# A change to a kernel

A Trainium2 kernel in raw Bass. Each change is traced through the code before it is run; then its result is given, and at the end why.

## The inputs

From the reference program:

~~~python
kernel_name = 'mk_adj_resnorm_d4_adj_r2_f8d417'
~~~

The reference program's inputs, by name, type and shape:

~~~text
x: float32 [4096, 128]
adj: float32 [4096, 4096]
L0_gnn_x2: float32 [4096, 128]
L0_gnn_eps1: float32 [1]
L0_gnn_eps2: float32 [1]
L0_gnn_W1: float32 [3, 128, 128]
L0_gnn_b1: float32 [3, 128]
L0_gnn_W2: float32 [3, 128, 128]
L0_gnn_b2: float32 [3, 128]
L0_gnn_Wm: float32 [128, 256]
L0_gnn_bm: float32 [128]
L1_gnn_W: float32 [128, 128]
L1_gnn_a: float32 [256, 1]
L2_gnn_W: float32 [128, 128]
L2_gnn_a: float32 [256]
L3_gnn_weight: float32 [128, 128]
L3_gnn_bias: float32 [128]
~~~

## The kernel

This version passes the check below. Parts that the changes do not touch are left out, as marked.

~~~python
import concourse.bass as bass
from concourse import mybir
from concourse.alu_op_type import AluOpType as ALU
from contextlib import ExitStack
import math
F32 = mybir.dt.float32
F32R = mybir.dt.float32r
U8 = mybir.dt.uint8
ACT = mybir.ActivationFunctionType
AX = mybir.AxisListType
P = 128
D = 128
N = 4096
BLOCK = 1024
BLOCKS = N // BLOCK
TILES = N // P
SUB = BLOCK // P
STREAM = BLOCKS * TILES
HALF = 512
RING = 4
SLOTS3 = 16
READY3 = TILES - SUB
SETUP_D = 15
ROOTS = (1, 1, 3, 2)
LN_EPS = 1e-5
MIN_NORM = 1e-15
MAX_NORM = 1.0 - 1e-5
CLIP = 1.0 - 2.0 ** -23
ATANH_MAX = 0.5 * (math.log1p(MAX_NORM) - math.log1p(-MAX_NORM))
class Chain:
    def __init__(self, eng, sem, per=0):
        self.eng, self.sem, self.per, self.n, self.blk = eng, sem, per, 0, 0
    def block(self, blk):
        self.blk, self.n = blk, 0
    def step(self, ins):
        ins.then_inc(self.sem, 1)
        self.n += 1
        self.eng.wait_ge(self.sem, self.blk * self.per + self.n)
    def end(self):
        assert self.n == self.per, (self.n, self.per)
def pipelined(eng, stream, epilogue, chain=None, before=None, tail=True):
    for jt in range(TILES):
        stream(0, jt)
        if before and jt < READY3:
            for step in range(jt * TILES // READY3, (jt + 1) * TILES // READY3):
                before(step)
    with eng.Fori(1, BLOCKS) as blk:
        if chain:
            chain.block(blk - 1)
        for jt in range(TILES):
            stream(blk, jt)
            epilogue(blk - 1, jt)
        if chain:
            chain.end()
    if chain:
        chain.block(BLOCKS - 1)
    if tail:
        for step in range(TILES):
            epilogue(BLOCKS - 1, step)
def build(nc, adj, x, x2, wmlp, bmlp, eps, bm, gw, gwt, glast, ga, hwt, hw, hbias, hbcol, ident_in, out):
    ctx = ExitStack()
    with ctx:
        def sb(name, shape, dt=F32):
            return ctx.enter_context(nc.sbuf_tensor(name, shape, dt))
        def sem(name):
            return ctx.enter_context(nc.semaphore(name))
        def sems(name, n=RING):
            return [sem(f"{name}{i}") for i in range(n)]
        xn = sb("xn", [P, N])
        x_head = sb("x_head", [P, N], F32R)
        x_rest = sb("x_rest", [P, N], F32R)
# ... lines 72 to 82 left out
        xT = sb("xT", [P, BLOCK])
        rows = sb("rows", [P, BLOCK])
        tmp = sb("tmp", [P, BLOCK])
        stats = sb("stats", [P, SUB, 6])
        mv = sb("mv", [P, SUB, 2])
# ... lines 88 to 122 left out
        ps = [ctx.enter_context(nc.psum_tensor(f"ps{i}", [P, HALF], F32)) for i in range(8)]
        mask_dram = nc.dram_tensor("mask_scratch", [STREAM * P, BLOCK], U8).ap()
# ... lines 125 to 152 left out
        rden_ready2 = sem("rden_ready2")
        final_rows = sem("final_rows")
        x_ready = [sem(f"x_ready_{k}") for k in range(4)]
        x_kept = [sem(f"x_kept_{k}") for k in range(3)]
        turned = {k: sem(f"turned_{k}") for k in (0, 1, 2)}
# ... lines 158 to 180 left out
        fin_d = sem("fin_d")
        fin_a = sem("fin_a")
        stored = sem("stored")
        block = ctx.enter_context(nc.Block())
        def col(buf, blk, it, n=1):
            return buf[:, bass.ds(blk * BLOCK + it * P, n * P)]
        CONSTS = [(wmlp_s, wmlp), (bmlp_s, bmlp), (eps_s, eps), (bm_s, bm), (gw_s, gw), (gwt_s, gwt),
# ... lines 188 to 190 left out
        def _(sp):
            def tile_rows(buf, t):
                return buf[bass.ds(t * P, P), :]
            def stream(load, between=lambda: None):
                for r in range(RING):
                    load(r, r, True)
# ... lines 197 to 200 left out
            def load_x(c):
                w = slice(c * BLOCK, (c + 1) * BLOCK)
                sp.dma_start(xn[:, w], x[:, w]).then_inc(x_in[c], 16)
                sp.dma_start(grow[:, w], x2[:, w]).then_inc(x_in[c], 16)
            def load0(t, r, first):
# ... lines 206 to 211 left out
            for t in range(TILES):
# ... lines 213 to 215 left out
                if t == SUB - 1:
                    for dst, src in CONSTS:
                        sp.dma_start(dst[:, 0:src.shape[1]], src).then_inc(consts_in, 16)
                if t == 2 * SUB - RING:
                    load_x(2)
# ... lines 221 to 231 left out
            def load_mask(k, t, r, first):
# ... lines 233 to 236 left out
                sp.dma_start(mask[:, r, :], tile_rows(mask_dram, t)).then_inc(tile_in[k][r], 16)
            stream(lambda t, r, first: load_mask(1, t, r, first))
            for r in range(RING):
                sp.wait_ge(tile_in[1][r], 16 * (STREAM // RING))
# ... lines 241 to 246 left out
            def load3(t, s):
                sp.dma_start(slot3(s), tile_rows(adj, t)).then_inc(tile3_in[s], 16)
            def load3_early():
                for s in range(2 * RING):
                    load3(s, s)
            stream(lambda t, r, first: load_mask(2, t, r, first), load3_early)
            for r in range(RING):
                sp.wait_ge(used[2], (r + 1) * TILES)
# ... lines 255 to 262 left out
            for blk in range(BLOCKS):
                sp.wait_ge(x_ready[3], blk + 1)
                sp.dma_start(out[:, blk * BLOCK:(blk + 1) * BLOCK], xn[:, blk * BLOCK:(blk + 1) * BLOCK]).then_inc(stored, 16)
            sp.wait_ge(stored, 16 * BLOCKS)
        @block.scalar
        def _(act):
            def split_head(k, blk, jt):
                r = jt % RING
                if k == 3:
                    src = slot3(jt % SLOTS3)
                    act.wait_ge(tile3_in[jt % SLOTS3], (blk * (TILES // SLOTS3) + jt // SLOTS3 + 1) * 16)
                else:
                    src = ring[:, r, :]
                    act.wait_ge(tile_in[k][r], (blk * (TILES // RING) + jt // RING + 1) * 16)
                if not (isinstance(blk, int) and blk == 0 and jt < RING):
                    act.wait_ge(multiplied[k], blk * TILES + jt - (RING - 1))
                nc.scalar.activation(head[:, r, :], src, ACT.Copy).then_inc(heads[k], 1)
            def turn_copy(k, blk):
                for h in range(2):
                    act.wait_ge(turned[k], blk * 2 + h + 1)
                    if k == 0:
                        nc.scalar.activation(xT[:, h * HALF:(h + 1) * HALF], ps[4 + h][:, :], ACT.Copy,
                                             accum_out=xsum[:, bass.ds(blk * 2 + h, 1)]).then_inc(xT_ready[k], 1)
                    else:
                        nc.scalar.activation(xT[:, h * HALF:(h + 1) * HALF], ps[4 + h][:, :],
                                             ACT.Copy).then_inc(xT_ready[k], 1)
# ... lines 289 to 293 left out
            def split_x(c):
                w = slice(c * BLOCK, (c + 1) * BLOCK)
                act.wait_ge(x_in[c], 32)
                nc.scalar.activation(x_head[:, w], xn[:, w], ACT.Copy).then_inc(split_h, 1)
                nc.scalar.activation(x2_head[:, w], grow[:, w], ACT.Copy).then_inc(split_h, 1)
            def stream0(blk, jt):
# ... lines 300 to 322 left out
                    keep_s1(0, blk)
            pipelined(act, stream0, epilogue0)
            def attention_tables(k):
                act.wait_ge(top_d[k], 3)
                nc.scalar.activation(Fj[:, :], s2[:, :], ACT.Exp, bias=small[:, 6:7], scale=0.2).then_inc(top_a[k], 1)
                nc.scalar.activation(Hj[:, :], s2[:, :], ACT.Exp, bias=small[:, 5:6], scale=0.8).then_inc(top_a[k], 1)
                for b in range(BLOCKS):
                    act.wait_ge(top_d[k], 4 + b)
                    nc.scalar.activation(grow[:, b * BLOCK:(b + 1) * BLOCK], grow[:, b * BLOCK:(b + 1) * BLOCK],
                                         ACT.Exp, scale=-0.8).then_inc(g_ready[k], 1)
            attention_tables(1)
            def square_sums(src, place, junk):
                for it in range(SUB):
                    last = nc.scalar.activation(squares[:, junk, it * P:(it + 1) * P], src[:, it * P:(it + 1) * P], ACT.Square,
                                                accum_out=sc[:, place, it:it + 1])
                return last
            def evacuate(k, blk):
                act.wait_ge(multiplied[k], (blk + 1) * TILES)
                for h in range(2):
                    nc.scalar.activation(hT[:, 0, h * HALF:(h + 1) * HALF], ps[h][:, :], ACT.Copy).then_inc(evac_a[k], 1)
            def apply_norm(k, blk, dst):
                act.wait_ge(norm_ready[k], blk + 1)
                for it in range(SUB):
                    last = nc.scalar.activation(dst(it), rows[:, it * P:(it + 1) * P], ACT.Identity,
                                                bias=nbias[:, it:it + 1], scale=rstd[:, it:it + 1])
                last.then_inc(x_ready[k], 1)
            def keep_rows(k, blk):
                act.wait_ge(x_ready[k], blk + 1)
                nc.scalar.activation(col(xn, blk, 0, SUB), rows[:, :], ACT.Copy).then_inc(x_kept[k], 1)
            def in_place(it):
                return rows[:, it * P:(it + 1) * P]
            def epilogue1(blk, step):
                if step == 2:
                    evacuate(1, blk)
                if step == 5:
                    act.wait_ge(rden_ready, blk + 1)
                    for it in range(SUB):
                        nc.scalar.activation(in_place(it), ps[4 + it // 3][:, (it % 3) * 130:(it % 3) * 130 + D], ACT.Copy,
                                             scale=rden[:, it:it + 1]).then_inc(scaled, 1)
                if step == 8:
                    act.wait_ge(elu_d, blk + 1)
                    nc.scalar.activation(tmp[:, :], tmp[:, :], ACT.Exp).then_inc(elu_a, 1)
                if step == 18:
                    apply_norm(1, blk, in_place)
                if step == 19:
                    keep_rows(1, blk)
                if step == 20:
                    turn_copy(1, blk)
                if step == 22:
                    keep_s1(1, blk)
            pipelined(act, nothing, epilogue1)
            attention_tables(2)
            def epilogue2(blk, step):
                if step == 2:
                    evacuate(2, blk)
                if step == 11:
                    apply_norm(2, blk, in_place)
                if step == 12:
                    keep_rows(2, blk)
                if step == 13:
                    turn_copy(2, blk)
                if step == 14:
                    square_sums(rows, 0, 0).then_inc(hyp_a, 1)
                if step == 15:
                    for b in range(3):
                        n = min(3, SUB - 3 * b)
                        act.wait_ge(scores[2], blk * 3 + b + 1)
                        src = ps[4 + b][:, 0:390].rearrange("p (t c) -> p t c", c=130)
                        nc.scalar.activation(sc[:, 2, 3 * b:3 * b + n], src[:, 0:n, D], ACT.Copy)
                        nc.scalar.activation(tmp[:, 3 * b * P:(3 * b + n) * P].rearrange("p (t c) -> p t c", c=P),
                                             src[:, 0:n, 0:D], ACT.Copy).then_inc(scored_a[2], 1)
                if step == 16:
                    act.wait_ge(scored_a[2], blk * 3 + 3)
                    square_sums(tmp, 1, 1).then_inc(hyp_a, 1)
                if step == 18:
                    act.wait_ge(hyp_d, blk * 6 + 1)
                    nc.scalar.activation(sc[:, 9, :], sc[:, 8, :], ACT.Ln).then_inc(hyp_a, 1)
                if step == 19:
                    act.wait_ge(hyp_d, blk * 6 + 2)
                    nc.scalar.activation(sc[:, 6, :], sc[:, 5, :], ACT.Tanh).then_inc(hyp_a, 1)
                if step == 21:
                    act.wait_ge(hyp_d, blk * 6 + 3)
                    for it in range(SUB):
                        last = nc.scalar.activation(rows[:, it * P:(it + 1) * P], hbias_s[:, :], ACT.Copy, scale=sc[:, 17, it:it + 1])
                    last.then_inc(hyp_a, 1)
                if step == 23:
                    act.wait_ge(hyp_d, blk * 6 + 4)
                    square_sums(tmp, 0, 2).then_inc(hyp_a, 1)
                if step == 25:
                    act.wait_ge(hyp_d, blk * 6 + 5)
                    nc.scalar.activation(sc[:, 9, :], sc[:, 8, :], ACT.Ln).then_inc(hyp_a, 1)
                if step == 27:
                    act.wait_ge(hyp_d, blk * 6 + 6)
                    for it in range(SUB):
                        last = nc.scalar.activation(col(x_head, blk, it), tmp[:, it * P:(it + 1) * P], ACT.Copy,
                                                    scale=sc[:, 16, it:it + 1])
                    last.then_inc(hyp_out_a, 1)
            pipelined(act, nothing, epilogue2, tail=False)
            def epilogue3(blk, step):
                if step == 2:
                    evacuate(3, blk)
                if step == 4:
                    for h in range(2):
                        act.wait_ge(natural[3], blk * 2 + h + 1)
                        nc.scalar.activation(rows[:, h * HALF:(h + 1) * HALF], ps[4 + h][:, :], ACT.Copy).then_inc(rows_read, 1)
                if step == 6:
                    act.wait_ge(rows_read, blk * 2 + 2)
                    square_sums(rows, 0, 0).then_inc(fin_a, 1)
                if step == 9:
                    act.wait_ge(relu_done, blk + 1)
                    square_sums(tmp, 1, 1).then_inc(fin_a, 1)
                if step == 15:
                    act.wait_ge(fin_d, blk + 1)
                    nc.scalar.activation(sc[:, 5, :], sc[:, 4, :], ACT.Tanh).then_inc(fin_a, 1)
                if step == 24:
                    apply_norm(3, blk, lambda it: col(xn, blk, it))
            pipelined(act, lambda blk, jt: split_head(3, blk, jt), epilogue3,
                      before=lambda step: epilogue2(BLOCKS - 1, step))
        @block.gpsimd
        def _(pool):
            nc.gpsimd.memset(ones[:, :], 1.0).then_inc(setup_p, 1)
            nc.gpsimd.memset(diag_ones[:, :], 1).then_inc(setup_p, 1)
            nc.gpsimd.memset(small[:, :], 0.0).then_inc(setup_p, 1)
            nc.gpsimd.memset(halves[:, 0:2 * SUB], 0.5).then_inc(setup_p, 1)
            nc.gpsimd.memset(halves[:, 2 * SUB:], -0.5).then_inc(setup_p, 1)
            nc.gpsimd.memset(gwd[:, :, :], 0.0).then_inc(setup_p, 1)
            pool.wait_ge(consts_in, 16 * len(CONSTS))
# ... lines 450 to 452 left out
            pool.wait_ge(split_r, 2 * BLOCKS)
            nc.gpsimd.tensor_tensor(xn[:, :].rearrange("p (t d) -> p t d", d=D), xn[:, :].rearrange("p (t d) -> p t d", d=D),
                                    bm_s[:, :].unsqueeze(1).broadcast_to([P, TILES, D]), ALU.add).then_inc(bm_added, 1)
            def root(k, blk, n, buf, exponent):
# ... lines 457 to 467 left out
            with pool.Fori(0, BLOCKS) as blk:
                pool.wait_ge(rows_read, blk * 2 + 2)
                nc.gpsimd.tensor_tensor(spare[:, :], halves[:, 0:1], halves[:, 0:1], ALU.mult)
                nc.gpsimd.tensor_scalar(tmp[:, :], rows[:, :], 0.0, None, ALU.max).then_inc(relu_done, 1)
                root(3, blk, 1, sc[:, 0:2, :], two_halves)
                root(3, blk, 2, rstd[:, :], minus_half)
        @block.vector
        def _(dve):
            def rest_of(k, blk, jt):
                r = jt % RING
                first = isinstance(blk, int) and jt < RING
                dve.wait_ge(heads[k], blk * TILES + jt + 1)
                if not first:
                    dve.wait_ge(multiplied[k], blk * TILES + jt - (RING - 1))
                src = slot3(jt % SLOTS3) if k == 3 else ring[:, r, :]
                nc.vector.tensor_tensor(rest[:, r, :], src, head[:, r, :].bitcast(F32),
                                        ALU.subtract).then_inc(rests[k], 1)
                if k == 0:
                    if not first:
                        dve.wait_ge(mask_out[r], (blk * (TILES // RING) + jt // RING) * 16)
                    nc.vector.tensor_scalar(mask[:, r, :], ring[:, r, :], 0.0, None, ALU.is_gt).then_inc(used[k], 1)
            def weigh(k, blk, jt):
# ... lines 490 to 493 left out
                nc.vector.scalar_tensor_tensor(ring[:, r, :], grow[:, bass.ds(blk * BLOCK, BLOCK)], Hj[:, jt:jt + 1],
                                               mask[:, r, :], ALU.max, ALU.mult).then_inc(used[k], 1)
            def row_stats(ch, its=range(SUB)):
                for it in its:
                    last = nc.vector.bn_stats(stats[:, it, :], rows[:, it * P:(it + 1) * P])
                ch.step(last)
            def deviation(k, ch):
                nc.vector.memset(small[:, 14:15], 0.0)
                for it in range(SUB):
                    last = nc.vector.bn_aggr(mv[:, it, :], stats[:, it, :])
                ch.step(last)
                nc.vector.tensor_scalar(rstd[:, :], mv[:, :, 1], LN_EPS, None, ALU.add).then_inc(root_asked[k], 1)
            def norm_bias(k, blk):
                dve.wait_ge(root_done[k], blk * ROOTS[k] + (2 if k == 3 else 1))
                nc.vector.scalar_tensor_tensor(nbias[:, :], mv[:, :, 0], -1.0, rstd[:, :], ALU.mult, ALU.mult).then_inc(norm_ready[k], 1)
            def normalise(k, blk):
                dve.wait_ge(root_done[k], blk + 1)
                for it in range(SUB):
                    r = rows[:, it * P:(it + 1) * P]
                    last = nc.vector.tensor_scalar(r, r, mv[:, it, 0:1], rstd[:, it:it + 1], ALU.subtract, ALU.mult)
                last.then_inc(x_ready[k], 1)
            def keep_rows(k, blk):
                dve.wait_ge(x_ready[k], blk + 1)
                nc.vector.tensor_scalar(col(xn, blk, 0, SUB), rows[:, :], 1.0, None, ALU.mult).then_inc(x_kept[k], 1)
            def keep_s2(k, blk):
                dve.wait_ge(scores[k], blk * 3 + 3)
                nc.vector.tensor_copy(s2[:, bass.ds(blk * SUB, SUB)], ps[4][:, 0:SUB]).then_inc(scored_d[k], 1)
            def split_x(c):
                w = slice(c * BLOCK, (c + 1) * BLOCK)
                dve.wait_ge(split_h, 2 * c + 1)
                nc.vector.tensor_tensor(x_rest[:, w], xn[:, w], x_head[:, w].bitcast(F32), ALU.subtract).then_inc(split_r, 1)
                dve.wait_ge(split_h, 2 * c + 2)
                nc.vector.tensor_tensor(x2_rest[:, w], grow[:, w], x2_head[:, w].bitcast(F32), ALU.subtract).then_inc(split_r, 1)
# ... lines 527 to 554 left out
            def epilogue0(blk, step):
# ... lines 556 to 567 left out
                if 11 <= step < 15:
                    b = step - 11
                    dve.wait_ge(natural[0], blk * 4 + b + 1)
                    ch0.step(nc.vector.tensor_tensor(rows[:, b * 256:(b + 1) * 256], ps[4 + b][:, 0:256], col(xn, blk, 2 * b, 2), ALU.add))
                    row_stats(ch0, (2 * b, 2 * b + 1))
                if step == 15:
                    deviation(0, ch0)
# ... lines 575 to 589 left out
            def attention_top(k):
                dve.wait_ge(scored_d[k - 1], BLOCKS)
                dve.wait_ge(x_kept[k - 1], BLOCKS)
                nc.vector.reduce_max(small[:, 2:3], s2[:, :], AX.X).then_inc(top_d[k], 1)
                dve.wait_ge(top_pe[k], 1)
                nc.vector.reduce_max(small[0:1, 3:4], ps[4][0:1, 0:P], AX.X).then_inc(top_d[k], 1)
                dve.wait_ge(top_pe[k], 2)
                ch = Chain(dve, chain_d[3 + k])
                nc.vector.tensor_copy(small[:, 4:5], ps[5][:, 0:1])
                nc.vector.tensor_scalar(small[:, 6:7], ps[5][:, 0:1], -0.2, None, ALU.mult)
                ch.step(nc.vector.tensor_scalar(small[:, 5:6], ps[5][:, 0:1], -0.8, None, ALU.mult))
                nc.vector.memset(small[:, 14:15], 0.0).then_inc(top_d[k], 1)
                dve.wait_ge(scored_a[k - 1], 2 * BLOCKS)
                for b in range(BLOCKS):
                    nc.vector.tensor_scalar(grow[:, b * BLOCK:(b + 1) * BLOCK], grow[:, b * BLOCK:(b + 1) * BLOCK],
                                            small[:, 4:5], 0.0, ALU.add, ALU.max).then_inc(top_d[k], 1)
                dve.wait_ge(top_a[k], 1)
                for b in range(BLOCKS):
                    xv = xn[:, b * BLOCK:(b + 1) * BLOCK].rearrange("p (t d) -> p t d", d=D)
                    xo = xf[:, b * BLOCK:(b + 1) * BLOCK].rearrange("p (t d) -> p t d", d=D)
                    fv = Fj[:, b * SUB:(b + 1) * SUB].unsqueeze(2)
                    nc.vector.tensor_tensor(xo[:, :, 0:D - 1], xv[:, :, 0:D - 1], fv.broadcast_to([P, SUB, D - 1]), ALU.mult)
                    nc.vector.tensor_copy(xo[:, :, D - 1:D], fv).then_inc(xf_ready[k], 1)
                if k == 1:
                    ch.step(nc.vector.reduce_sum(small[:, 7:8], xsum[:, :], AX.X))
                    nc.vector.tensor_scalar(sqs[:, :], ones[:, :], small[:, 7:8], 1.0 / N, ALU.mult, ALU.mult).then_inc(top_d[k], 1)
                    dve.wait_ge(top_pe[k], 3)
                    nc.vector.tensor_copy(meanwh[:, :], ps[6][:, 0:D]).then_inc(top_d[k], 1)
                dve.wait_ge(top_a[k], 2)
            def denominators(k, blk, done, ch):
                for b in range(3):
                    n = min(3, SUB - 3 * b)
                    dve.wait_ge(natural[k], blk * 3 + b + 1)
                    src = ps[4 + b][:, 0:390].rearrange("p (t c) -> p t c", c=130)[:, 0:n, D]
                    last = nc.vector.tensor_copy(den[:, 3 * b:3 * b + n], src)
                ch.step(last)
                ch.step(nc.vector.tensor_scalar(zero[:, :], den[:, :], 0.0, None, ALU.is_equal))
# ... lines 627 to 637 left out
            def epilogue1(blk, step):
                if step == 4:
                    denominators(1, blk, rden_ready, ch1)
                if step in (6, 7):
                    for it in range(4 * (step - 6), 4 * (step - 5)):
                        dve.wait_ge(scaled, blk * SUB + it + 1)
                        last = nc.vector.scalar_tensor_tensor(rows[:, it * P:(it + 1) * P], meanwh[:, :], zero[:, it:it + 1],
                                                              rows[:, it * P:(it + 1) * P], ALU.mult, ALU.add)
                    ch1.step(last)
                if step == 8:
                    nc.vector.tensor_scalar(tmp[:, :], rows[:, :], 0.0, None, ALU.min).then_inc(elu_d, 1)
                if step == 9:
                    ch1.step(nc.vector.scalar_tensor_tensor(rows[:, :], rows[:, :], 0.0, col(xn, blk, 0, SUB), ALU.max, ALU.add))
                if step == 11:
                    dve.wait_ge(elu_a, blk + 1)
                    ch1.step(nc.vector.scalar_tensor_tensor(rows[:, :], tmp[:, :], -1.0, rows[:, :], ALU.add, ALU.add))
                if 12 <= step < 16:
                    row_stats(ch1, (2 * step - 24, 2 * step - 23))
                if step == 16:
                    deviation(1, ch1)
                if step == 18:
                    norm_bias(1, blk)
                if step == 22:
                    keep_s2(1, blk)
            pipelined(dve, stream1, epilogue1, ch1)
            attention_top(2)
            ch2 = Chain(dve, chain_d[2], 38)
            def artanh_ln(ch, t):
                ch.step(nc.vector.tensor_scalar(sc[:, 10, :], sc[:, t, :], -1.0, 1.0, ALU.mult, ALU.add))
                ch.step(nc.vector.reciprocal(sc[:, 10, :], sc[:, 10, :]))
                ch.step(nc.vector.scalar_tensor_tensor(sc[:, 7, :], sc[:, t, :], 2.0, sc[:, 10, :], ALU.mult, ALU.mult))
                nc.vector.tensor_scalar(sc[:, 8, :], sc[:, 7, :], 1.0, None, ALU.add).then_inc(hyp_d, 1)
            def artanh_rest(ch, o, asked, ln):
                dve.wait_ge(hyp_d, asked)
                ch.step(nc.vector.tensor_scalar(sc[:, 10, :], sc[:, 8, :], -1.0, None, ALU.add))
                ch.step(nc.vector.tensor_scalar(sc[:, 11, :], sc[:, 10, :], 0.0, None, ALU.is_equal))
                ch.step(nc.vector.tensor_tensor(sc[:, 10, :], sc[:, 10, :], sc[:, 11, :], ALU.add))
                ch.step(nc.vector.reciprocal(sc[:, 10, :], sc[:, 10, :]))
                dve.wait_ge(hyp_a, ln)
                ch.step(nc.vector.tensor_tensor(sc[:, 9, :], sc[:, 9, :], sc[:, 11, :], ALU.add))
                ch.step(nc.vector.tensor_tensor(sc[:, 9, :], sc[:, 9, :], sc[:, 10, :], ALU.mult))
                ch.step(nc.vector.scalar_tensor_tensor(sc[:, o, :], sc[:, 7, :], 0.5, sc[:, 9, :], ALU.mult, ALU.mult))
# ... lines 680 to 683 left out
            def epilogue2(blk, step):
                if step == 4:
                    denominators(2, blk, rden_ready2, ch2)
                if 5 <= step < 9:
                    for it in (2 * step - 10, 2 * step - 9):
                        last = nc.vector.scalar_tensor_tensor(rows[:, it * P:(it + 1) * P], nat(it), rden[:, it:it + 1],
                                                              col(xn, blk, it), ALU.mult, ALU.add)
                    last.then_inc(rows_done, 1)
                if 6 <= step < 10:
                    dve.wait_ge(rows_done, blk * 4 + step - 5)
                    row_stats(ch2, (2 * step - 12, 2 * step - 11))
                if step == 10:
                    deviation(2, ch2)
                if step == 11:
                    norm_bias(2, blk)
                if step == 17:
                    dve.wait_ge(hyp_a, blk * 7 + 2)
                    nc.vector.tensor_scalar(sc[:, 3:5, :], sc[:, 0:2, :], MIN_NORM ** 2, None, ALU.max).then_inc(root_asked[2], 1)
                if step == 18:
                    dve.wait_ge(root_done[2], blk * 3 + 2)
                    nc.vector.reciprocal(sc[:, 12, :], sc[:, 3, :])
                    nc.vector.reciprocal(sc[:, 13, :], sc[:, 4, :])
                    ch2.step(nc.vector.tensor_scalar(sc[:, 14, :], sc[:, 3, :], CLIP, None, ALU.min))
                    artanh_ln(ch2, 14)
                if step == 19:
                    artanh_rest(ch2, 15, blk * 6 + 1, blk * 7 + 3)
                    ch2.step(nc.vector.tensor_tensor(sc[:, 12, :], sc[:, 4, :], sc[:, 12, :], ALU.mult))
                    nc.vector.tensor_tensor(sc[:, 5, :], sc[:, 12, :], sc[:, 15, :], ALU.mult).then_inc(hyp_d, 1)
                if step == 21:
                    dve.wait_ge(hyp_a, blk * 7 + 4)
                    ch2.step(nc.vector.scalar_tensor_tensor(sc[:, 6, :], sc[:, 6, :], MAX_NORM, sc[:, 13, :], ALU.min, ALU.mult))
                    ch2.step(nc.vector.tensor_tensor(sc[:, 12, :], sc[:, 6, :], sc[:, 6, :], ALU.mult))
                    nc.vector.tensor_tensor(sc[:, 12, :], sc[:, 12, :], sc[:, 1, :], ALU.mult)
                    ch2.step(nc.vector.scalar_tensor_tensor(sc[:, 13, :], sc[:, 2, :], bconst[:, 1:2], sc[:, 6, :], ALU.mult, ALU.mult))
                    ch2.step(nc.vector.tensor_scalar(sc[:, 14, :], sc[:, 13, :], 2.0, 1.0, ALU.mult, ALU.add))
                    nc.vector.scalar_tensor_tensor(sc[:, 15, :], sc[:, 14, :], bconst[:, 2:3], sc[:, 6, :], ALU.add, ALU.mult)
                    nc.vector.tensor_scalar(sc[:, 17, :], sc[:, 12, :], -1.0, 1.0, ALU.mult, ALU.add)
                    ch2.step(nc.vector.scalar_tensor_tensor(sc[:, 18, :], sc[:, 12, :], bconst[:, 2:3], sc[:, 14, :], ALU.mult, ALU.add))
                    ch2.step(nc.vector.tensor_scalar(sc[:, 18, :], sc[:, 18, :], MIN_NORM, None, ALU.max))
                    ch2.step(nc.vector.reciprocal(sc[:, 18, :], sc[:, 18, :]))
                    nc.vector.tensor_tensor(sc[:, 15, :], sc[:, 15, :], sc[:, 18, :], ALU.mult)
                    nc.vector.scalar_tensor_tensor(sc[:, 17, :], sc[:, 17, :], bconst[:, 1:2], sc[:, 18, :], ALU.mult, ALU.mult).then_inc(hyp_d, 1)
                if step == 22:
                    dve.wait_ge(hyp_d, blk * 6 + 3)
                    dve.wait_ge(hyp_a, blk * 7 + 5)
                if step in (22, 23):
                    for it in range(4 * (step - 22), 4 * (step - 21)):
                        t = tmp[:, it * P:(it + 1) * P]
                        last = nc.vector.scalar_tensor_tensor(t, t, sc[:, 15, it:it + 1], rows[:, it * P:(it + 1) * P], ALU.mult, ALU.add)
                if step == 23:
                    last.then_inc(hyp_d, 1)
                if step == 24:
                    dve.wait_ge(hyp_a, blk * 7 + 6)
                    nc.vector.tensor_scalar(sc[:, 3, :], sc[:, 0, :], MIN_NORM ** 2, None, ALU.max).then_inc(root_asked[2], 1)
                if step == 25:
                    dve.wait_ge(root_done[2], blk * 3 + 3)
                    nc.vector.reciprocal(sc[:, 12, :], sc[:, 3, :])
                    ch2.step(nc.vector.tensor_scalar(sc[:, 14, :], sc[:, 3, :], MAX_NORM, None, ALU.min))
                    artanh_ln(ch2, 14)
                if step == 26:
                    artanh_rest(ch2, 15, blk * 6 + 5, blk * 7 + 7)
                    nc.vector.tensor_tensor(sc[:, 16, :], sc[:, 15, :], sc[:, 12, :], ALU.mult).then_inc(hyp_d, 1)
                if step == 28:
                    dve.wait_ge(hyp_d, blk * 6 + 6)
                    dve.wait_ge(hyp_out_a, blk + 1)
                if step in (28, 29):
                    for it in range(4 * (step - 28), 4 * (step - 27)):
                        last = nc.vector.scalar_tensor_tensor(col(x_rest, blk, it), tmp[:, it * P:(it + 1) * P], sc[:, 16, it:it + 1],
                                                              col(x_head, blk, it).bitcast(F32), ALU.mult, ALU.subtract)
                if step == 29:
                    last.then_inc(hyp_out_d, 1)
            pipelined(dve, stream2, epilogue2, ch2, tail=False)
            ch3 = Chain(dve, chain_d[3], 11)
            def epilogue3(blk, step):
                if step == 12:
                    dve.wait_ge(fin_a, blk * 3 + 2)
                    nc.vector.tensor_scalar(sc[:, 0:2, :], sc[:, 0:2, :], MIN_NORM ** 2, None, ALU.max).then_inc(root_asked[3], 1)
                if step == 14:
                    dve.wait_ge(root_done[3], blk * 2 + 1)
                    ch3.step(nc.vector.reciprocal(sc[:, 3, :], sc[:, 0, :]))
                    ch3.step(nc.vector.scalar_tensor_tensor(sc[:, 2, :], sc[:, 0, :], ATANH_MAX, sc[:, 3, :], ALU.min, ALU.mult))
                    ch3.step(nc.vector.tensor_tensor(sc[:, 4, :], sc[:, 1, :], sc[:, 2, :], ALU.mult))
                    nc.vector.tensor_scalar(sc[:, 4, :], sc[:, 4, :], MIN_NORM, None, ALU.max).then_inc(fin_d, 1)
                if step == 16:
                    dve.wait_ge(fin_d, blk + 1)
                    ch3.step(nc.vector.reciprocal(sc[:, 6, :], sc[:, 4, :]))
                    dve.wait_ge(fin_a, blk * 3 + 3)
                    ch3.step(nc.vector.scalar_tensor_tensor(sc[:, 5, :], sc[:, 5, :], MAX_NORM, sc[:, 6, :], ALU.min, ALU.mult))
                    ch3.step(nc.vector.tensor_tensor(sc[:, 5, :], sc[:, 5, :], sc[:, 2, :], ALU.mult))
                if 17 <= step < 21:
                    for it in (2 * step - 34, 2 * step - 33):
                        last = nc.vector.scalar_tensor_tensor(rows[:, it * P:(it + 1) * P], tmp[:, it * P:(it + 1) * P], sc[:, 5, it:it + 1],
                                                              col(xn, blk, it), ALU.mult, ALU.add)
                    last.then_inc(final_rows, 1)
                if 18 <= step < 22:
                    dve.wait_ge(final_rows, blk * 4 + step - 17)
                    row_stats(ch3, (2 * step - 36, 2 * step - 35))
                if step == 22:
                    deviation(3, ch3)
                if step == 24:
                    norm_bias(3, blk)
            pipelined(dve, lambda blk, jt: rest_of(3, blk, jt), epilogue3, ch3,
                      before=lambda step: epilogue2(BLOCKS - 1, step))
        @block.tensor
        def _(pe):
            def weight_setup():
                pe.wait_ge(consts_in, 16 * len(CONSTS))
                for l in range(2):
                    nc.tensor.matmul(ps[7][:, 2 * l:2 * l + 2], gwt_s[:, l * D:(l + 1) * D], ga_s[:, 2 * l:2 * l + 2], start=True, stop=True)
                nc.tensor.matmul(ps[7][:, 4:5], hw_s[:, :], hbcol_s[:, :], start=True, stop=True).then_inc(setup_pe, 1)
            def split_products(k, blk, jt, operands):
# ... lines 795 to 810 left out
            def turn(k, blk):
                pe.wait_ge(x_ready[k], blk + 1)
                for h in range(2):
                    for q in range(4):
                        last = nc.tensor.transpose(ps[4 + h][:, q * P:(q + 1) * P], rows[:, (4 * h + q) * P:(4 * h + q + 1) * P], ident[:, :])
                    last.then_inc(turned[k], 1)
            def score(k, blk):
                l = k
                for h in range(2):
                    pe.wait_ge(xT_ready[k], blk * 2 + h + 1)
                    nc.tensor.matmul(ps[6 + h][:, :], wa1[:, l, :], xT[:, h * HALF:(h + 1) * HALF],
                                     start=True, stop=True).then_inc(scores[k], 1)
                for it in range(SUB):
                    last = nc.tensor.matmul(ps[4][:, it:it + 1], xT[:, it * P:(it + 1) * P], wa[:, l, 1:2], start=True, stop=True)
                last.then_inc(scores[k], 1)
# ... lines 826 to 857 left out
            def attention_top(k):
                pe.wait_ge(top_d[k], 1)
                pe.wait_ge(scored_a[k - 1], 2 * BLOCKS)
                nc.tensor.transpose(ps[4][0:1, 0:P], small[:, 2:3], ident[:, :]).then_inc(top_pe[k], 1)
                pe.wait_ge(top_d[k], 2)
                nc.tensor.matmul(ps[5][:, 0:1], ones[0:1, :], small[0:1, 3:4], start=True, stop=True).then_inc(top_pe[k], 1)
                if k == 1:
                    pe.wait_ge(top_d[k], 8)
                    nc.tensor.matmul(ps[6][:, 0:D], sqs[:, :], gw_s[:, 0:D], start=True, stop=True).then_inc(top_pe[k], 1)
                    pe.wait_ge(top_d[k], 9)
            def attention_stream(k, blk, jt):
                if jt == 0 and not isinstance(blk, int):
                    pe.wait_ge(evac_a[k], blk * 2)
                if isinstance(blk, int) and jt % SUB == 0:
                    pe.wait_ge(xf_ready[k], jt // SUB + 1)
                pe.wait_ge(used[k], blk * TILES + jt + 1)
                for h in range(2):
                    last = nc.tensor.matmul(ps[h][:, :], xf[:, jt * P:(jt + 1) * P], ring[:, jt % RING, h * HALF:(h + 1) * HALF],
                                            start=(jt == 0), stop=(jt == TILES - 1))
                last.then_inc(multiplied[k], 1)
            def attention_rows(k, blk):
                pe.wait_ge(evac_a[k], blk * 2 + 2)
                for it in range(SUB):
                    last = nc.tensor.matmul(ps[4 + it // 3][:, (it % 3) * 130:(it % 3) * 130 + D + 1], hT[:, 0, it * P:(it + 1) * P],
                                            gwd[:, k - 1, :], start=True, stop=True)
                    if it % 3 == 2 or it == SUB - 1:
                        last.then_inc(natural[k], 1)
            attention_top(1)
            def epilogue1(blk, step):
                if step == 1:
                    attention_rows(1, blk)
                if step == 16:
                    turn(1, blk)
                if step == 18:
                    score(1, blk)
            pipelined(pe, lambda blk, jt: attention_stream(1, blk, jt), epilogue1)
            attention_top(2)
            def epilogue2(blk, step):
                if step == 1:
                    attention_rows(2, blk)
                if step == 10:
                    turn(2, blk)
                if step == 12:
                    pe.wait_ge(xT_ready[2], blk * 2 + 2)
                    for it in range(SUB):
                        last = nc.tensor.matmul(ps[4 + it // 3][:, (it % 3) * 130:(it % 3) * 130 + D + 1], xT[:, it * P:(it + 1) * P],
                                                hwt_s[:, :], start=True, stop=True)
                        if it % 3 == 2 or it == SUB - 1:
                            last.then_inc(scores[2], 1)
            pipelined(pe, lambda blk, jt: attention_stream(2, blk, jt), epilogue2, tail=False)
            def stream3(blk, jt):
                if isinstance(blk, int):
                    if jt == 0:
                        pe.wait_ge(evac_a[2], BLOCKS * 2)
# ... lines 912 to 917 left out
            def epilogue3(blk, step):
                if step == 1:
                    pe.wait_ge(evac_a[3], blk * 2 + 2)
                    for h in range(2):
                        for q in range(4):
                            it = 4 * h + q
                            last = nc.tensor.transpose(ps[4 + h][:, q * P:(q + 1) * P], hT[:, 0, it * P:(it + 1) * P], ident[:, :])
                        last.then_inc(natural[3], 1)
            pipelined(pe, stream3, epilogue3, before=lambda step: epilogue2(BLOCKS - 1, step))
def kernel(**inputs):
    import numpy as np
    import concourse.bacc as bacc
    from concourse.bass_utils import run_bass_kernel_spmd
    a = {k: np.asarray(v) for k, v in inputs.items()}
    def rows(v):
        return np.ascontiguousarray(v.reshape(TILES, P, D).transpose(1, 0, 2).reshape(P, N))
    def everywhere(v):
        return np.ascontiguousarray(np.broadcast_to(v.reshape(1, -1), (P, v.size)))
# ... lines 936 to 938 left out
    arrays = {
        "adj": np.ascontiguousarray(a["adj"].reshape(BLOCKS, BLOCK, TILES, P).transpose(0, 2, 3, 1)).reshape(STREAM * P, BLOCK),
        "x": rows(a["x"]),
        "x2": rows(a["L0_gnn_x2"]),
        "wmlp": np.ascontiguousarray(np.concatenate([w.T for w in W1] + [w.T for w in W2] + [Wm[:, :D].T, Wm[:, D:].T], axis=1)),
        "bmlp": np.ascontiguousarray(np.concatenate([a["L0_gnn_b1"], a["L0_gnn_b2"]]).T),
# ... lines 945 to 958 left out
    for name, v in arrays.items():
        feed[f"in_{name}"] = v
        args.append(nc.dram_tensor(f"in_{name}", v.shape, mybir.dt.from_np(v.dtype), kind="ExternalInput").ap())
    args.append(nc.dram_tensor("out_rows", (P, N), F32, kind="ExternalOutput").ap())
# ... lines 963 to 967 left out
~~~

## The check

Each version is built for the chip and then run in the instruction-level simulator with its race detector on. The run must end, and the outputs must be finite and agree with the reference within bounds. A version can fail by a data race, a semaphore race, a deadlock, NaN or inf, wrong values, a read of memory that it has not written, or a refusal by the build. The simulator fills memory that was never written with NaN and refuses most reads of bytes that still belong to an earlier tile.

## Change 1, to the kernel above

~~~diff
--- before.py
+++ after.py
@@ -331,8 +331,8 @@
                     nc.scalar.activation(grow[:, b * BLOCK:(b + 1) * BLOCK], grow[:, b * BLOCK:(b + 1) * BLOCK],
                                          ACT.Exp, scale=-0.8).then_inc(g_ready[k], 1)
             attention_tables(1)
-            def square_sums(src, place, junk):
-                for it in range(SUB):
+            def square_sums(src, place, junk, its=range(SUB)):
+                for it in its:
                     last = nc.scalar.activation(squares[:, junk, it * P:(it + 1) * P], src[:, it * P:(it + 1) * P], ACT.Square,
                                                 accum_out=sc[:, place, it:it + 1])
                 return last
@@ -340,12 +340,13 @@
                 act.wait_ge(multiplied[k], (blk + 1) * TILES)
                 for h in range(2):
                     nc.scalar.activation(hT[:, 0, h * HALF:(h + 1) * HALF], ps[h][:, :], ACT.Copy).then_inc(evac_a[k], 1)
-            def apply_norm(k, blk, dst):
+            def apply_norm(k, blk, dst, its=range(SUB)):
                 act.wait_ge(norm_ready[k], blk + 1)
-                for it in range(SUB):
+                for it in its:
                     last = nc.scalar.activation(dst(it), rows[:, it * P:(it + 1) * P], ACT.Identity,
                                                 bias=nbias[:, it:it + 1], scale=rstd[:, it:it + 1])
-                last.then_inc(x_ready[k], 1)
+                if it == SUB - 1:
+                    last.then_inc(x_ready[k], 1)
             def keep_rows(k, blk):
                 act.wait_ge(x_ready[k], blk + 1)
                 nc.scalar.activation(col(xn, blk, 0, SUB), rows[:, :], ACT.Copy).then_inc(x_kept[k], 1)
@@ -375,15 +376,15 @@
             def epilogue2(blk, step):
                 if step == 2:
                     evacuate(2, blk)
-                if step == 11:
+                if step == 13:
                     apply_norm(2, blk, in_place)
-                if step == 12:
+                if step == 14:
                     keep_rows(2, blk)
-                if step == 13:
+                if step == 15:
                     turn_copy(2, blk)
-                if step == 14:
+                if step == 16:
                     square_sums(rows, 0, 0).then_inc(hyp_a, 1)
-                if step == 15:
+                if step == 17:
                     for b in range(3):
                         n = min(3, SUB - 3 * b)
                         act.wait_ge(scores[2], blk * 3 + b + 1)
@@ -391,27 +392,27 @@
                         nc.scalar.activation(sc[:, 2, 3 * b:3 * b + n], src[:, 0:n, D], ACT.Copy)
                         nc.scalar.activation(tmp[:, 3 * b * P:(3 * b + n) * P].rearrange("p (t c) -> p t c", c=P),
                                              src[:, 0:n, 0:D], ACT.Copy).then_inc(scored_a[2], 1)
-                if step == 16:
+                if step == 18:
                     act.wait_ge(scored_a[2], blk * 3 + 3)
                     square_sums(tmp, 1, 1).then_inc(hyp_a, 1)
-                if step == 18:
+                if step == 22:
                     act.wait_ge(hyp_d, blk * 6 + 1)
                     nc.scalar.activation(sc[:, 9, :], sc[:, 8, :], ACT.Ln).then_inc(hyp_a, 1)
-                if step == 19:
+                if step == 23:
                     act.wait_ge(hyp_d, blk * 6 + 2)
                     nc.scalar.activation(sc[:, 6, :], sc[:, 5, :], ACT.Tanh).then_inc(hyp_a, 1)
-                if step == 21:
+                if step == 24:
                     act.wait_ge(hyp_d, blk * 6 + 3)
                     for it in range(SUB):
                         last = nc.scalar.activation(rows[:, it * P:(it + 1) * P], hbias_s[:, :], ACT.Copy, scale=sc[:, 17, it:it + 1])
                     last.then_inc(hyp_a, 1)
-                if step == 23:
+                if step == 26:
                     act.wait_ge(hyp_d, blk * 6 + 4)
                     square_sums(tmp, 0, 2).then_inc(hyp_a, 1)
-                if step == 25:
+                if step == 30:
                     act.wait_ge(hyp_d, blk * 6 + 5)
                     nc.scalar.activation(sc[:, 9, :], sc[:, 8, :], ACT.Ln).then_inc(hyp_a, 1)
-                if step == 27:
+                if step == 31:
                     act.wait_ge(hyp_d, blk * 6 + 6)
                     for it in range(SUB):
                         last = nc.scalar.activation(col(x_head, blk, it), tmp[:, it * P:(it + 1) * P], ACT.Copy,
@@ -425,17 +426,21 @@
                     for h in range(2):
                         act.wait_ge(natural[3], blk * 2 + h + 1)
                         nc.scalar.activation(rows[:, h * HALF:(h + 1) * HALF], ps[4 + h][:, :], ACT.Copy).then_inc(rows_read, 1)
-                if step == 6:
+                if step in (6, 7):
                     act.wait_ge(rows_read, blk * 2 + 2)
-                    square_sums(rows, 0, 0).then_inc(fin_a, 1)
-                if step == 9:
+                    last = square_sums(rows, 0, 0, range(4 * (step - 6), 4 * (step - 5)))
+                    if step == 7:
+                        last.then_inc(fin_a, 1)
+                if step in (10, 11):
                     act.wait_ge(relu_done, blk + 1)
-                    square_sums(tmp, 1, 1).then_inc(fin_a, 1)
-                if step == 15:
+                    last = square_sums(tmp, 1, 1, range(4 * (step - 10), 4 * (step - 9)))
+                    if step == 11:
+                        last.then_inc(fin_a, 1)
+                if step == 18:
                     act.wait_ge(fin_d, blk + 1)
                     nc.scalar.activation(sc[:, 5, :], sc[:, 4, :], ACT.Tanh).then_inc(fin_a, 1)
-                if step == 24:
-                    apply_norm(3, blk, lambda it: col(xn, blk, it))
+                if 28 <= step < 32:
+                    apply_norm(3, blk, lambda it: col(xn, blk, it), range(2 * step - 56, 2 * step - 54))
             pipelined(act, lambda blk, jt: split_head(3, blk, jt), epilogue3,
                       before=lambda step: epilogue2(BLOCKS - 1, step))
         @block.gpsimd
@@ -657,7 +662,7 @@
                     deviation(1, ch1)
                 if step == 18:
                     norm_bias(1, blk)
-                if step == 22:
+                if step == 26:
                     keep_s2(1, blk)
             pipelined(dve, stream1, epilogue1, ch1)
             attention_top(2)
@@ -694,22 +699,22 @@
                     row_stats(ch2, (2 * step - 12, 2 * step - 11))
                 if step == 10:
                     deviation(2, ch2)
-                if step == 11:
+                if step == 12:
                     norm_bias(2, blk)
-                if step == 17:
+                if step == 19:
                     dve.wait_ge(hyp_a, blk * 7 + 2)
                     nc.vector.tensor_scalar(sc[:, 3:5, :], sc[:, 0:2, :], MIN_NORM ** 2, None, ALU.max).then_inc(root_asked[2], 1)
-                if step == 18:
+                if step == 21:
                     dve.wait_ge(root_done[2], blk * 3 + 2)
                     nc.vector.reciprocal(sc[:, 12, :], sc[:, 3, :])
                     nc.vector.reciprocal(sc[:, 13, :], sc[:, 4, :])
                     ch2.step(nc.vector.tensor_scalar(sc[:, 14, :], sc[:, 3, :], CLIP, None, ALU.min))
                     artanh_ln(ch2, 14)
-                if step == 19:
+                if step == 22:
                     artanh_rest(ch2, 15, blk * 6 + 1, blk * 7 + 3)
                     ch2.step(nc.vector.tensor_tensor(sc[:, 12, :], sc[:, 4, :], sc[:, 12, :], ALU.mult))
                     nc.vector.tensor_tensor(sc[:, 5, :], sc[:, 12, :], sc[:, 15, :], ALU.mult).then_inc(hyp_d, 1)
-                if step == 21:
+                if step == 23:
                     dve.wait_ge(hyp_a, blk * 7 + 4)
                     ch2.step(nc.vector.scalar_tensor_tensor(sc[:, 6, :], sc[:, 6, :], MAX_NORM, sc[:, 13, :], ALU.min, ALU.mult))
                     ch2.step(nc.vector.tensor_tensor(sc[:, 12, :], sc[:, 6, :], sc[:, 6, :], ALU.mult))
@@ -723,64 +728,62 @@
                     ch2.step(nc.vector.reciprocal(sc[:, 18, :], sc[:, 18, :]))
                     nc.vector.tensor_tensor(sc[:, 15, :], sc[:, 15, :], sc[:, 18, :], ALU.mult)
                     nc.vector.scalar_tensor_tensor(sc[:, 17, :], sc[:, 17, :], bconst[:, 1:2], sc[:, 18, :], ALU.mult, ALU.mult).then_inc(hyp_d, 1)
-                if step == 22:
+                if step == 24:
                     dve.wait_ge(hyp_d, blk * 6 + 3)
                     dve.wait_ge(hyp_a, blk * 7 + 5)
-                if step in (22, 23):
-                    for it in range(4 * (step - 22), 4 * (step - 21)):
+                if step in (24, 25):
+                    for it in range(4 * (step - 24), 4 * (step - 23)):
                         t = tmp[:, it * P:(it + 1) * P]
                         last = nc.vector.scalar_tensor_tensor(t, t, sc[:, 15, it:it + 1], rows[:, it * P:(it + 1) * P], ALU.mult, ALU.add)
-                if step == 23:
+                if step == 25:
                     last.then_inc(hyp_d, 1)
-                if step == 24:
+                if step == 27:
                     dve.wait_ge(hyp_a, blk * 7 + 6)
                     nc.vector.tensor_scalar(sc[:, 3, :], sc[:, 0, :], MIN_NORM ** 2, None, ALU.max).then_inc(root_asked[2], 1)
-                if step == 25:
+                if step == 29:
                     dve.wait_ge(root_done[2], blk * 3 + 3)
                     nc.vector.reciprocal(sc[:, 12, :], sc[:, 3, :])
                     ch2.step(nc.vector.tensor_scalar(sc[:, 14, :], sc[:, 3, :], MAX_NORM, None, ALU.min))
                     artanh_ln(ch2, 14)
-                if step == 26:
+                if step == 30:
                     artanh_rest(ch2, 15, blk * 6 + 5, blk * 7 + 7)
                     nc.vector.tensor_tensor(sc[:, 16, :], sc[:, 15, :], sc[:, 12, :], ALU.mult).then_inc(hyp_d, 1)
-                if step == 28:
+                if step == 31:
                     dve.wait_ge(hyp_d, blk * 6 + 6)
                     dve.wait_ge(hyp_out_a, blk + 1)
-                if step in (28, 29):
-                    for it in range(4 * (step - 28), 4 * (step - 27)):
+                    for it in range(SUB):
                         last = nc.vector.scalar_tensor_tensor(col(x_rest, blk, it), tmp[:, it * P:(it + 1) * P], sc[:, 16, it:it + 1],
                                                               col(x_head, blk, it).bitcast(F32), ALU.mult, ALU.subtract)
-                if step == 29:
                     last.then_inc(hyp_out_d, 1)
             pipelined(dve, stream2, epilogue2, ch2, tail=False)
             ch3 = Chain(dve, chain_d[3], 11)
             def epilogue3(blk, step):
-                if step == 12:
+                if step == 13:
                     dve.wait_ge(fin_a, blk * 3 + 2)
                     nc.vector.tensor_scalar(sc[:, 0:2, :], sc[:, 0:2, :], MIN_NORM ** 2, None, ALU.max).then_inc(root_asked[3], 1)
-                if step == 14:
+                if step == 16:
                     dve.wait_ge(root_done[3], blk * 2 + 1)
                     ch3.step(nc.vector.reciprocal(sc[:, 3, :], sc[:, 0, :]))
                     ch3.step(nc.vector.scalar_tensor_tensor(sc[:, 2, :], sc[:, 0, :], ATANH_MAX, sc[:, 3, :], ALU.min, ALU.mult))
                     ch3.step(nc.vector.tensor_tensor(sc[:, 4, :], sc[:, 1, :], sc[:, 2, :], ALU.mult))
                     nc.vector.tensor_scalar(sc[:, 4, :], sc[:, 4, :], MIN_NORM, None, ALU.max).then_inc(fin_d, 1)
-                if step == 16:
+                if step == 19:
                     dve.wait_ge(fin_d, blk + 1)
                     ch3.step(nc.vector.reciprocal(sc[:, 6, :], sc[:, 4, :]))
                     dve.wait_ge(fin_a, blk * 3 + 3)
                     ch3.step(nc.vector.scalar_tensor_tensor(sc[:, 5, :], sc[:, 5, :], MAX_NORM, sc[:, 6, :], ALU.min, ALU.mult))
                     ch3.step(nc.vector.tensor_tensor(sc[:, 5, :], sc[:, 5, :], sc[:, 2, :], ALU.mult))
-                if 17 <= step < 21:
-                    for it in (2 * step - 34, 2 * step - 33):
+                if 21 <= step < 25:
+                    for it in (2 * step - 42, 2 * step - 41):
                         last = nc.vector.scalar_tensor_tensor(rows[:, it * P:(it + 1) * P], tmp[:, it * P:(it + 1) * P], sc[:, 5, it:it + 1],
                                                               col(xn, blk, it), ALU.mult, ALU.add)
                     last.then_inc(final_rows, 1)
-                if 18 <= step < 22:
-                    dve.wait_ge(final_rows, blk * 4 + step - 17)
-                    row_stats(ch3, (2 * step - 36, 2 * step - 35))
-                if step == 22:
+                if 22 <= step < 26:
+                    dve.wait_ge(final_rows, blk * 4 + step - 21)
+                    row_stats(ch3, (2 * step - 44, 2 * step - 43))
+                if step == 26:
                     deviation(3, ch3)
-                if step == 24:
+                if step == 28:
                     norm_bias(3, blk)
             pipelined(dve, lambda blk, jt: rest_of(3, blk, jt), epilogue3, ch3,
                       before=lambda step: epilogue2(BLOCKS - 1, step))
@@ -886,18 +889,18 @@
             def epilogue1(blk, step):
                 if step == 1:
                     attention_rows(1, blk)
-                if step == 16:
+                if step == 18:
                     turn(1, blk)
-                if step == 18:
+                if step == 21:
                     score(1, blk)
             pipelined(pe, lambda blk, jt: attention_stream(1, blk, jt), epilogue1)
             attention_top(2)
             def epilogue2(blk, step):
                 if step == 1:
                     attention_rows(2, blk)
-                if step == 10:
+                if step == 12:
                     turn(2, blk)
-                if step == 12:
+                if step == 14:
                     pe.wait_ge(xT_ready[2], blk * 2 + 2)
                     for it in range(SUB):
                         last = nc.tensor.matmul(ps[4 + it // 3][:, (it % 3) * 130:(it % 3) * 130 + D + 1], xT[:, it * P:(it + 1) * P],
~~~

### Trace

1. The hunks, in order.
- ACT `square_sums` gains `its=range(SUB)`; it touches `squares` and `sc[:, place, it]`.
- ACT `apply_norm` gains `its`; `x_ready[k]` is incremented only if `it == SUB - 1`.
- ACT `epilogue2`: steps 11,12,13,14,15,16,18,19,21,23,25,27 become 13,14,15,16,17,18,22,23,24,26,30,31.
- ACT `epilogue3`: square sums split over 6,7 and 10,11; Tanh 15→18; `apply_norm` split over 28..31.
- DVE `epilogue1`: `keep_s2` 22→26.
- DVE `epilogue2`: `norm_bias` 12, then 19,21,22,23,24/25,27,29,30,31; the `x_rest` loop is one step.
- DVE `epilogue3`: 13,16,19, rows 21..24, stats 22..25, `deviation` 26, `norm_bias` 28.
- PE: `turn(1)` 18, `score(1)` 21, `turn(2)` 12, layer-2 scores 14.

2. Helper defaults. `apply_norm(1, ...)` and `apply_norm(2, ...)` use range(8), so `it` ends at 7 and `x_ready` gets one increment. For k=3, step 28 gives range(0,2), step 29 range(2,4), step 31 range(6,8). Only step 31 increments, so SP's `x_ready[3] >= blk + 1` is met once per block. The Trainium skill's PSUM page states that the ScalarE queue is strict FIFO, so the last activation covers the six earlier ones, with `split_head` instructions between them.

3. Square sums in layer 3. Step 6 gives range(0,4), step 7 range(4,8) with the increment; steps 10 and 11 the same for `tmp`. `fin_a` receives 1 at step 7, 1 at step 11 and 1 at step 18: three per block. DVE waits `blk*3+2` at 13 and `blk*3+3` at 19. The counts agree for blk 0 (2, 3) and blk 3 (11, 12).

4. Layer 3 indices on DVE. Step 21 writes `rows` for (0,1), step 24 for (6,7). Stats at 22 take (0,1) after `final_rows >= blk*4+1`; at 25 they take (6,7) after `blk*4+4`. Stats trail the writes by one step. Chain count: 3 at step 16, 3 at 19, 4 from stats, 1 from `deviation`: 11, as `ch3` demands.

5. Does layer 3 deadlock against its stream? ACT at jt has issued heads up to jt+1; `rest_of` needs `heads >= jt+1`; ACT and DVE need `multiplied` jt−3. So ACT may wait for a DVE event at its own step or earlier, and DVE may wait for an ACT event up to four jt later. ACT 18 waits for DVE 16; DVE 19 for ACT 18; DVE 13 for ACT 11; ACT 28 for DVE 28, whose stream part needs head 28, already issued. PE step 1 waits `evac_a[3]` from ACT step 2, and ACT at jt 2 needs no more than the previous block's tail products. No cycle among printed waits.

6. Layer 3 memory. ACT now reads `rows`, `nbias` and `rstd` until step 31. The next writer of `rows` is ACT itself at the next step 4, after its wait for `natural[3]`, which PE raises only after waiting for the `evac_a[3]` increments of ACT's step 2. The next DVE writes of `rows` and `rstd` follow its `fin_a` wait, which follows ACT's next square sums. Pool's next `rows` access is a read, after `rows_read`. Pool's next `tmp` write follows `root(3, blk, 2)`, asked by DVE's `deviation`, after the last `tmp` reads at step 24. DVE's reads of `xn` at 21..24 precede `norm_ready`, which precedes ACT's writes into `xn`.

7. Layer 2 counts on `hyp_a` (7 per block): ACT 16, 18, 22, 23, 24, 26, 30 give 1..7. DVE waits 2 at step 19, 3 at 22, 4 at 23, 5 at 24, 6 at 27, 7 at 30. `hyp_d` (6): DVE 21, 22, 23, 25, 29, 30 give 1..6. ACT waits 1 at 22, 2 at 23, 3 at 24, 4 at 26, 5 at 30, 6 at 31. The order of values is unchanged. `hyp_out_a` comes from ACT 31, awaited by DVE 31. `ch2` steps are only moved, so its 38 stands.

8. Last layer-2 block, run by `before`: jt runs steps jt*32//24 up to (jt+1)*32//24. jt 8: 10,11; jt 9: 12; jt 10: 13; jt 11: 14,15; jt 13: 17; jt 14: 18,19; jt 16: 21; jt 17: 22,23; jt 18: 24; jt 20: 26,27; jt 22: 29; jt 23: 30,31. Step 31 is still run.
PE 12 (jt 9) waits for ACT 13 (jt 10), which needs `multiplied[3] >= 7`; PE has already issued 10. PE 14 (jt 11) waits for ACT 15 (jt 11), needing 8 of 12. ACT 13 waits for DVE 12 (jt 9), whose head exists. ACT 22 (jt 17) waits for DVE 21 (jt 16). DVE 22 waits for ACT 22, then ACT 23 for DVE 22, DVE 23 for ACT 23: a forward alternation. At jt 23: ACT 30 waits for DVE 29, DVE 30 for ACT 30, ACT 31 for DVE 30, DVE 31 for ACT 31. All steps advance.

9. Does the later `hyp_out_d` arrive too late? It was at step 29, jt 22, and is now at jt 23. Layer 3 needs the last eight tiles from jt = 24 (READY3 = 24). The waits in `stream3` are left out; on DVE the increment still precedes `rest_of(3, 0, 24)`, and PE at jt ≤ 23 depends only on rests DVE issues before its step 31.

10. Layer 2 memory. ACT 17 writes `tmp`; DVE's previous reads of it at step 31 precede DVE's next `norm_bias`, and ACT 13 has waited for `norm_ready`. ACT 24 overwrites `rows` after `turned[2]` was awaited at ACT 15, so PE's transposes are done. DVE step 5 of the next block rewrites `rows` after DVE's own reads at 24, 25, and after `hyp_a` covered ACT's write. `ps[4..6]`: `nat` reads precede `x_ready`, then PE turns; ACT's copies at step 17 precede the next `evac_a[2]` that PE's `attention_rows` awaits.

11. Layer 1. PE 18 `turn` waits for ACT 18, fed by DVE 18; each stream part is already issued. PE 21 waits for ACT 20's `turn_copy`, which waits for PE 18. ACT's stream is `nothing`. DVE 26 waits for three `scores` from PE 21, needing 22 weighed tiles; DVE has issued 27.

12. Can PE overwrite `ps[4]` before the later `keep_s2` has read it? The next writer is `attention_rows(1, blk+1)`. It waits `evac_a[1] >= (blk+1)*2+2`, and ACT's `evacuate` waits `multiplied >= (blk+2)*TILES`. That product needs the tile weighed at jt 31 of the iteration in which `keep_s2(blk)` ran at 26. `stream1` is left out, but a ring of 4 allows at most tiles close to jt; the printed ring waits keep weighing near it. After the last block `attention_top(2)` on DVE waits `scored_d[1] >= BLOCKS` before PE's `top_d`.

13. Pool's `root` order is unchanged: asked by DVE 10, 19, 27 in layer 2 and 13, 26 in layer 3. Its body is left out. No operand changed shape or memory, and nothing was allocated, so no build rule is newly met.

14. Weighing. No count, index or bank order breaks. The riskiest new access is `keep_s2` reading `ps[4]` at step 26, closed by the `evac_a[k]` wait in `attention_rows`; next is the last layer-2 block at jt 23, which advances by alternation. The forecast is a pass.

Verdict before the run: it passes the check (chance of passing: 90 in 100).

### Result

The version passed the check.

## Why change 1 passed

A near version deadlocked:

~~~text
DeadlockException: Deadlock detected!
simulate(): machine quiescent with 49 timeline(s) still parked — deadlock:
  core 0 I-1313: parked on SemWait { wait: SyncWait { sync_type: semaphore, id: 173, ant_name: Some("norm_ready_2"), wait_mode: sem_ge_imm, wait_value: Some(4), wait_reg: None }, receive_overhead_ns: 8 }
  core 0 I-1820: parked on SemWait { wait: SyncWait { sync_type: semaphore, id: 147, ant_name: Some("root_asked_2"), wait_mode: sem_ge_reg, wait_value: None, wait_reg: Some("Pool_tmp_1817") }, receive_overhead_ns: 35 }
[cut]
~~~

From that version to this one (the hunks that bear on the fault; one other is left out):

~~~diff
--- before.py
+++ after.py
@@ -377,13 +377,13 @@
                 if step == 2:
                     evacuate(2, blk)
-                if step == 11:
+                if step == 13:
                     apply_norm(2, blk, in_place)
-                if step == 12:
+                if step == 14:
                     keep_rows(2, blk)
-                if step == 13:
+                if step == 15:
                     turn_copy(2, blk)
-                if step == 14:
+                if step == 16:
                     square_sums(rows, 0, 0).then_inc(hyp_a, 1)
-                if step == 15:
+                if step == 17:
                     for b in range(3):
                         n = min(3, SUB - 3 * b)
~~~

The rule comes from the code. In `pipelined`, `stream(0, jt)` precedes `before(step)`. In layer 3, `rest_of` makes DVE wait for ACT's head of the same `jt`. An ACT step may therefore wait only for a DVE step at the same or an earlier `jt`.

The place where the two versions part is the last layer-2 block. The 32 steps are spread over 24 `jt`: steps 10 and 11 at jt 8, step 12 at jt 9, step 13 at jt 10. DVE's `norm_bias(2, blk)` is at step 12, after `rest_of(3, 0, 9)`, which needs `heads[3] >= 10`. ACT's `if step == 13: apply_norm` comes after head 10 is issued, so DVE can reach `norm_bias`.

The near version left ACT at `if step == 11`, jt 8, with only nine heads issued. ACT waits for `norm_ready_2`, and DVE (likely, as its wait is cut from the message) for the tenth head. The message shows `norm_ready_2` with `wait_value: Some(4)`, which is `blk + 1` for blk 3. Blocks 0 to 2 got through because ACT's layer-2 stream is `nothing`. The parked `root_asked_2` wait is likely Pool awaiting DVE's request at step 19, a consequence.

Had only ACT's `Ln` stayed at step 18 (jt 14), it would wait for DVE's step 21 (jt 16), the same cycle later; not run.

On a chip. No chip run of this version is shown, and a pass in the simulator leaves that open.

The trace in hindsight. The forecast was right. Step 8 decided it: it mapped steps to `jt` and closed the critical pair with "ACT 13 waits for DVE 12 (jt 9), whose head exists". Step 5 had stated the general rule. Step 14 ranked `keep_s2` above this pair, although the near version's failure lies here.

One count is off: step 2 says that the last activation "covers the six earlier ones", but `apply_norm(3, ...)` issues eight, so seven precede it, six of them at steps 28 to 30. The FIFO argument holds all the same. 

Steps 9, 11, 12 and 13 rest partly on left-out bodies: `stream3`, `stream1`, `weigh`, `root`. Step 12's "a ring of 4 allows at most tiles close to jt" is a guess about `stream1`. The pass settles in the simulator that no deadlock or reported race arises there.

To carry over. When epilogue steps are re-timed on several engines that also stream in lockstep, map each wait and its increment to the stream index where they run, including the block squeezed into fewer indices. Then check that the waiting engine has already issued the stream work its producer needs first.
